# A change to a kernel

A Trainium2 kernel in raw Bass. Each change is traced through the code before it is run; then its result is given, and at the end why.

## The inputs

From the reference program:

~~~python
kernel_name = 'mk_gnn_resnorm_d1_gnn_r8_71a1ea'
~~~

The reference program's inputs, by name, type and shape:

~~~text
x: float32 [12500, 16]
src: int32 [400000]
dst: int32 [400000]
edge_attr_13: float32 [400000, 13]
L0_gnn_fnet_w1: float32 [13, 32]
L0_gnn_fnet_b1: float32 [32]
L0_gnn_fnet_w2: float32 [32, 256]
L0_gnn_fnet_b2: float32 [256]
L0_gnn_gru_w_ih: float32 [48, 16]
L0_gnn_gru_w_hh: float32 [48, 16]
L0_gnn_gru_b_ih: float32 [48]
L0_gnn_gru_b_hh: float32 [48]
~~~

## The kernel

This version passes the check below. Parts that the changes do not touch are left out, as marked.

~~~python
from contextlib import ExitStack
import concourse.bass as bass
from concourse import mybir
P = 128
BANK = 512
F32 = mybir.dt.float32
I32 = mybir.dt.int32
U32 = mybir.dt.uint32
ALU = mybir.AluOpType
ACT = mybir.ActivationFunctionType
AX_X = mybir.AxisListType.X
WIN = 12
SPAN = 160
XWIN = 64
TPB = 16
BPS = 4
TPS = TPB * BPS
HT = 8
HPB = TPB // HT
HPS = TPS // HT
QT = 4
QPB = TPB // QT
QPS = TPS // QT
TQ = TPB // 2
META = 16
QUADS = 4
# ... lines 27 to 33 stand in the diff
    SE = TPS * P
    EFR = ef_t.shape[1]
    HA = w2_oi.shape[0]
    HID = HA - 1
    WC = C * C
    CA = C + 1
    EDGE_TILES = 3125
    NBLK = NSUP * BPS
    NT = NSUP * TPS
    PAIRS = NSUP // 2
# ... lines 44 to 49 stand in the diff
    JW = BANK // P
# ... lines 51 to 56 stand in the diff
        if not isinstance(s, int) or s < NSUP - 1:
            return HT
        return max(0, min(HT, EDGE_TILES - (s * TPS + b * TPB + half * HT)))
# ... lines 60 to 77 stand in the diff
            return ctx.enter_context(nc.sbuf_tensor(name, shape, dt))
        def ps(name, shape):
            return ctx.enter_context(nc.psum_tensor(name, shape, F32))
        def sem(name):
            return ctx.enter_context(nc.semaphore(name))
        w1_sb = sb("w1_sb", [EFR, HT * HA])
        w2s = sb("w2s", [P, C, 2 * C])
        w2_sb = sb("w2_sb", [HA, WC])
# ... lines 86 to 90 left out
        iota = sb("iota", [P, SPAN])
# ... lines 92 to 105 left out
        ef = sb("ef", [EFR, 2, HPS, P])
        h_sb = sb("h_sb", [P, 2, TPS, HA])
        xg = sb("xg", [P, 2, TPS, CA])
        rel = sb("rel", [P, NT])
        fan = sb("fan", [P, 2, HT, CA, WIN])
# ... lines 111 to 114 left out
        place = sb("place", [GROUP, 2 * BPS, SPAN])
        acc_all = sb("acc_all", [P, N + SPAN])
# ... lines 117 to 120 left out
        h_x = sb("h_x", [P, HA])
        x_x = sb("x_x", [P, C])
        rel_x = sb("rel_x", [P, 1])
        h_xt = sb("h_xt", [HA, P])
# ... lines 125 to 131 stand in the diff
        off_b = acc_all[:, 0:NT]
# ... lines 133 to 138 stand in the diff
            "p (q j c) -> p q j c", q=QUADS, j=RJ)
        cent = fan[:].rearrange("p k a b c -> p (k a b c)")[0:RP, 0:QUADS * RJ * C].rearrange(
# ... lines 141 to 156 stand in the diff
        s_xrows = sem("s_xrows")
        s_fill = sem("s_fill")
        s_iota = sem("s_iota")
# ... lines 160 to 164 left out
        s_slot = sem("s_slot")
        s_rel = sem("s_rel")
# ... lines 167 to 172 stand in the diff
        s_fan = sem("s_fan")
        s_p = sem("s_p")
# ... lines 175 to 178 left out
        s_agg_t = sem("s_agg_t")
        s_place = sem("s_place")
        s_sc = sem("s_sc")
        s_add = sem("s_add")
        s_super = sem("s_super")
# ... lines 184 to 201 left out
        s_table = sem("s_table")
# ... lines 203 to 210 left out
        def node_rows(table, c):
            off, w, _, jn = STEPS[c]
            return table.rearrange("(q n) c -> q n c", q=QUADS)[:, off:off + w, :].rearrange(
                "q (p j) c -> p q (j c)", j=jn)
        def step_rows(t, c):
            _, _, j, jn = STEPS[c]
# ... lines 217 to 230 left out
        def is_first(i, par):
            return isinstance(i, int) and i == 0 and par == 0
        def is_last(i):
            return isinstance(i, int) and i == PAIRS
        def wait_pos(eng, s, value):
            if not (isinstance(value, int) and value <= 0):
                eng.wait_ge(s, value)
        @block.sync
        def _(sp):
            for rnd in range(ROUNDS):
                def emit(i, par, rnd=rnd):
                    sup = 2 * i + par
                    done = rnd * NSUP + sup - 1
                    buf, _ = ring(rnd, i, par)
                    wait_pos(sp, s_super, done)
                    sp.dma_start(idx[:, buf, :], src_tiles[bass.ds(sup * P, P), :]).then_inc(s_idx[buf], 16)
# ... lines 247 to 253 stand in the diff
            for c in range(NS):
                sp.dma_start(node_rows(out, c), step_rows(rows, c)).then_inc(s_out, 16)
            sp.wait_ge(s_out, 16 * NS)
            sp.wait_ge(s_table, 16 * NS * (ROUNDS - 1))
        @block.gpsimd
        def _(pool):
            pool.iota(lane[0:WIN, :], [[1, 1]], base=0, channel_multiplier=1,
# ... lines 261 to 275 stand in the diff
                    wait_pos(pool, s_super, rnd * NSUP + sup - 1)
# ... lines 277 to 286 stand in the diff
                for_supers(pool, emit)
                if rnd < ROUNDS - 1:
                    for c, (off, w, _, _) in enumerate(STEPS):
                        pool.wait_ge(s_norm, NS * rnd + c + 1)
                        nodes = acc[:, 0:N].rearrange("a (q n) -> a q n", q=QUADS)[:, :, off:off + w]
                        pool.memset(nodes, 0.0).then_inc(s_zero, 1)
                    pool.memset(acc[:, N:N + SPAN], 0.0).then_inc(s_zero, 1)
        @block.scalar
        def _(act):
            act.wait_ge(s_idx[0], 16)
            act.dma_start(dst_nat[0:NSUP, :], dst_rows).then_inc(s_dst, 16)
            act.wait_ge(s_fill, FILLED_NET)
            act.dma_start(w1_sb[:], w1_diag).then_inc(s_net, 16)
            for j in range(2):
                act.dma_start(w2s[j * XWIN:j * XWIN + HA, :, j * C:(j + 1) * C], w2_io).then_inc(s_net, 16)
            act.dma_start(w2_sb[:], w2_oi).then_inc(s_net, 16)
            act.dma_start(dst_sb, dst_tiles).then_inc(s_dst, 16)
            act.wait_ge(s_iota, 1)
# ... lines 305 to 312 left out
            act.dma_start(base_b, base_d.rearrange("s t -> (s t)").unsqueeze(0)
                          .to_broadcast([P, NT])).then_inc(s_meta, 16)
            act.dma_start(low_b[:], low_d.rearrange("s t -> (s t)").unsqueeze(0)
                          .to_broadcast([P, NBLK])).then_inc(s_meta, 16)
            act.dma_start(meta[:], meta_d.rearrange("s m -> (s m)").unsqueeze(0)).then_inc(s_meta, 16)
            for t in range(TQ):
                act.dma_start(slot_of[t * WIN:(t + 1) * WIN, :],
                              shift_d[t].rearrange("s g -> (s g)").unsqueeze(0)
                              .to_broadcast([WIN, NSUP * 2 * BPS])).then_inc(s_slot, 16)
            act.wait_ge(s_fill, FILLED_GRU)
            for q in range(QUADS):
# ... lines 324 to 327 left out
                act.dma_start(bias[h_of, :], gate_b).then_inc(s_gru, 16)
                act.dma_start(mh[h_of, :], x_t[:, q * Q:(q + 1) * Q]).then_inc(s_gru, 16)
# ... lines 330 to 336 stand in the diff
                bank = ps_p[k % 2][0:PROWS, 0:2 * CA * WIN].rearrange(
                    "p (u i n) -> p u i n", u=2, i=CA)[:, :, 0:ci, :]
                at = b * TQ + 2 * k
                act.copy(pev[0:PROWS, 0:ci, at:at + 2, :].rearrange("p i u n -> p u i n"),
                         bank).then_inc(s_pev, 1)
# ... lines 342 to 346 left out
            def keep_turned(rnd, sup):
                kinds = 2 if rnd == 0 else 1
                act.wait_ge(s_turn, sup + 1)
                act.copy(agg_t[:].rearrange("p g (a k c) -> p g a k c", a=3, k=1)[:, :, 0:2 * kinds - 1:2, 0, :],
                         ps_agg[0:GROUP, 2 * GROUP:2 * GROUP + kinds * P].rearrange(
                             "p (k g c) -> p g k c", k=kinds, c=C)).then_inc(s_agg_t, 1)
            def pack(rnd, c):
                off, w, _, _ = STEPS[c]
                if rnd == 0:
                    for q in range(0, QUADS, 2):
                        last = act.copy(inv_q[QS * q:QS * q + C, off:off + w],
                                        acc[CNT:CNT + C, q * Q + off:q * Q + off + w])
                    last.then_inc(s_cnt, 1)
                for q in range(QUADS):
                    last = act.copy(mh[QS * q:QS * q + C, off:off + w],
                                    acc[0:C, q * Q + off:q * Q + off + w])
                last.then_inc(s_pack, 1)
            def to_rows(rnd, c):
                k = rnd * NS + c + 1
                act.wait_ge(s_tr, k)
                act.copy(step_rows(rows, c), step_bank(c)).then_inc(s_rows, 1)
                act.wait_ge(s_rows, k)
# ... lines 369 to 374 stand in the diff
                    buf, _ = ring(rnd, i, par)
# ... lines 376 to 390 stand in the diff
                act.wait_ge(s_gru, 16 * GRU_LOADS)
                act.activation(warm[:], bias[:, 0:1], ACT.Sigmoid)
# ... lines 393 to 395 left out
                for c, (off, w, _, _) in enumerate(STEPS):
                    k = rnd * NS + c
# ... lines 398 to 411 left out
                if rnd < ROUNDS - 1:
                    to_rows(rnd, NS - 1)
            act.wait_ge(s_ln, 1)
            act.activation(stat[:, 2], stat[:, 1], ACT.Sqrt, bias=eps[0:RP, :],
                           scale=1.0 / C).then_inc(s_sd, 1)
        @block.tensor
        def _(pe):
            pe.wait_ge(s_net, 16 * NET_LOADS)
            def hidden(rnd, i, par, sup, k):
# ... lines 421 to 434 stand in the diff
                        for j in range(2):
                            t = 2 * j + u
                            last = pe.matmul(
                                ps_p[k % 2][j * XWIN:j * XWIN + HA, u * CA * WIN:u * CA * WIN + cols],
                                h_sb[:, buf, b * TPB + k * QT + t, :],
                                fan[:, k // 2, (k % 2) * QT + t].rearrange("p i n -> p (i n)")[:, 0:cols],
                                start=True, stop=True)
                    last.then_inc(s_p, 1)
            def aggregate(rnd, sup):
                pe.wait_ge(s_pev, (sup + 1) * QPS)
                pe.wait_ge(s_super, sup + 1)
                for i in range(C):
                    for b in range(BPS):
                        last = pe.matmul(ps_agg[b * 2 * C:(b + 1) * 2 * C, 0:GROUP], w2s[0:PROWS, i, :],
                                         pev[0:PROWS, i, b * TQ:(b + 1) * TQ, :].rearrange("p t n -> p (t n)"),
                                         start=(i == 0), stop=(i == C - 1))
                if rnd == 0:
                    for b in range(BPS):
                        last = pe.matmul(ps_agg[b * 2 * C:(b + 1) * 2 * C, GROUP:2 * GROUP], pick[0:PROWS, :],
                                         pev[0:PROWS, C, b * TQ:(b + 1) * TQ, :].rearrange("p t n -> p (t n)"),
                                         start=True, stop=True)
                last.then_inc(s_agg, 1)
            def turn(rnd, sup):
                pe.wait_ge(s_agg_sb, sup + 1)
                for kind in range(2 if rnd == 0 else 1):
                    lo = 2 * GROUP + kind * P
# ... lines 461 to 478 stand in the diff
            pe.wait_ge(s_meta, 48)
            pe.wait_ge(s_fill, FILLED_PSUM)
# ... lines 481 to 484 left out
            for rnd in range(ROUNDS):
                if rnd > 0:
                    pe.wait_ge(s_rows, NS * rnd)
                def emit(i, par, rnd=rnd):
                    s = 2 * i + par
                    sup = rnd * NSUP + s
                    buf, _ = ring(rnd, i, par)
                    pe.wait_ge(s_relu, (sup + 1) * HPS)
# ... lines 493 to 509 stand in the diff
                        with pe.Fori(0, BPS) as b:
                            n_x = pe.value_load(meta[0:1, bass.ds(s * META + BPS + b, 1)],
                                                min_val=0, max_val=N // XWIN + 1)
                            with pe.If(n_x > 0):
                                with pe.Fori(0, TPB):
                                    pe.reg_add(tiles_x, tiles_x, 1)
                                    pe.wait_ge(s_stage_x, tiles_x)
                                    pe.matmul(ps_x[0:HA, 0:P], h_x[:], ident[:],
                                              start=True, stop=True).then_inc(s_turn_x, 1)
                                    pe.wait_ge(s_ht_x, tiles_x)
                                    pe.matmul(ps_x[:, P:P + WC], h_xt[:], w2_sb[:],
                                              start=True, stop=True).then_inc(s_w_x, 1)
                                    with pe.Fori(0, n_x):
                                        pe.reg_add(sums_x, sums_x, 1)
                                        pe.wait_ge(s_hot_x, sums_x)
                                        pe.matmul(ps_x[0:CNT + C, P + WC:P + WC + XWIN], msg_x[:], hot_x[:],
                                                  start=True, stop=True).then_inc(s_sum_x, 1)
# ... lines 527 to 533 stand in the diff
                pe.wait_ge(s_agg_t, (rnd + 1) * NSUP)
                def transposes(c):
                    off, w, _, jn = STEPS[c]
                    pe.wait_ge(s_new, rnd * NS + c + 1)
                    if c >= 2:
                        pe.wait_ge(s_rows, rnd * NS + c - 1)
                    for j in range(jn):
                        col = TR_BANK0 + (c % 2) * BANK + j * P
                        nodes = mh[:, off:off + w].rearrange("c (p j) -> c j p", j=jn)[:, j, :]
                        last = pe.matmul(ps_all[0:RP, col:col + P], nodes, ident[:], start=True, stop=True)
                    last.then_inc(s_tr, 1)
# ... lines 545 to 561 left out
        def _(dve):
            links = [0]
            def link(ins):
                links[0] += 1
                ins.then_inc(s_link, 1)
                dve.wait_ge(s_link, links[0])
# ... lines 568 to 576 left out
            for j in range(2):
                dve.memset(pick[j * XWIN + HID:j * XWIN + HA, j * C:(j + 1) * C], 1.0)
            dve.drain().then_inc(s_fill, 1)
            dve.memset(eps[:], LN_EPS)
# ... lines 581 to 586 stand in the diff
            dve.tensor_reduce(lo_hi[:, 1, :], by_tile, AX_X, ALU.max).then_inc(s_tab, 1)
            dve.wait_ge(s_tab, 2)
            dve.tensor_reduce(low[:], lo_hi[:, 0, :].rearrange("s (b t) -> s b t", b=BPS),
                              AX_X, ALU.min).then_inc(s_tab, 1)
            dve.wait_ge(s_tab, 3)
            low_t = low[:].unsqueeze(2).to_broadcast([NSUP, BPS, TPB])
            def by_block(t):
                return t.rearrange("s (b t) -> s b t", b=BPS)
            dve.tensor_tensor(by_block(shift[:]), by_block(lo_hi[:, 0, :]), low_t,
                              ALU.subtract).then_inc(s_tab, 1)
            dve.tensor_tensor(by_block(far[:]), by_block(lo_hi[:, 1, :]), low_t,
                              ALU.subtract).then_inc(s_tab, 1)
            dve.tensor_tensor(over[:], lo_hi[:, 1, :], lo_hi[:, 0, :], ALU.subtract).then_inc(s_tab, 1)
# ... lines 600 to 610 left out
            dve.tensor_copy(meta_w[:, 0:BPS], low[:]).then_inc(s_tab, 1)
# ... lines 612 to 615 left out
            dve.tensor_reduce(meta_w[:, BPS:2 * BPS], by_block(far_i[:]), AX_X, ALU.max).then_inc(s_tab, 1)
# ... lines 617 to 623 left out
            link(dve.tensor_tensor(in_tiles(off_b), in_tiles(base_b),
                                   low_b[:].unsqueeze(2).to_broadcast([P, NBLK, TPB]), ALU.subtract))
            link(dve.tensor_scalar(out_b, off_b, float(SPAN - WIN) + 0.5, None, ALU.is_ge))
            link(dve.scalar_tensor_tensor(out=out_b, in0=rel[:], scalar=float(WIN) - 0.5, in1=out_b,
                                          op0=ALU.is_ge, op1=ALU.max))
            link(dve.scalar_tensor_tensor(out=off_b, in0=off_b, scalar=float(XWIN), in1=out_b,
                                          op0=ALU.add, op1=ALU.mult))
            link(dve.tensor_tensor(rel[:], rel[:], off_b, ALU.add))
            dve.memset(acc_all[0:CNT + C, :], 0.0)
            dve.memset(inv_all[:], 1.0)
            dve.wait_ge(s_slot, 16 * TQ)
# ... lines 635 to 641 stand in the diff
            sums_x = dve.alloc_register("sums_x")
            dve.reg_mov(sums_x, 0)
            start_x = dve.alloc_register("start_x")
            near = iota_ps[:, 0:WIN].unsqueeze(1).to_broadcast([P, HT, WIN])
            def one_hot(s, b, half):
                col = s * TPS + (b * TPB + half * HT)
                dve.tensor_tensor(hot[:, half], near,
                                  rel[:, bass.ds(col, HT)].unsqueeze(2).to_broadcast([P, HT, WIN]),
                                  ALU.is_equal).then_inc(s_hot, 1)
            def spread(rnd, i, par, sup, b, half):
                buf, _ = ring(rnd, i, par)
                at = b * TPB + half * HT
                ci = CA if rnd == 0 else C
# ... lines 655 to 676 stand in the diff
            for rnd in range(ROUNDS):
                if rnd > 0:
                    dve.wait_ge(s_zero, (NS + 1) * rnd)
                one_hot(0, 0, 0)
# ... lines 681 to 692 stand in the diff
                            elif b + 1 < BPS:
# ... lines 694 to 702 stand in the diff
                        dve.drain()
                        with dve.Fori(0, BPS) as b:
                            n_x = dve.value_load(meta[0:1, bass.ds(s * META + BPS + b, 1)],
                                                 min_val=0, max_val=N // XWIN + 1)
                            with dve.If(n_x > 0):
                                start = dve.value_load(meta[0:1, bass.ds(s * META + b, 1)],
                                                       min_val=0, max_val=N)
                                with dve.Fori(0, TPB) as t:
# ... lines 711 to 728 left out
                                    with dve.Fori(0, n_x):
# ... lines 730 to 736 left out
                                        at_x = dve.snap(start_x, min_val=0, max_val=N)
                                        window = acc[:, bass.ds(at_x, XWIN)]
                                        dve.tensor_tensor(window, window,
                                                          ps_x[0:CNT + C, P + WC:P + WC + XWIN], ALU.add)
                                        dve.drain()
                                        dve.reg_add(start_x, start_x, XWIN)
# ... lines 743 to 749 stand in the diff
                    both, inv = mh[:, off:off + w], inv_q[:, off:off + w]
                    if rnd == 0:
                        for q in range(1, QUADS, 2):
                            last = dve.tensor_copy(inv_q[QS * q:QS * q + C, off:off + w],
                                                   acc[CNT:CNT + C, q * Q + off:q * Q + off + w])
                        link(last)
                        dve.wait_ge(s_cnt, c + 1)
                        link(dve.tensor_scalar(inv, inv, 1.0, None, ALU.max))
                        link(dve.reciprocal(inv, inv))
                    dve.wait_ge(s_pack, rnd * NS + c + 1)
                    dve.tensor_tensor(both, both, inv, ALU.mult).then_inc(s_norm, 1)
                def before_n(c):
                    w = STEPS[c][1]
                    r, t = r_q[:, c % 2, 0:w], t_q[:, c % 2, 0:w]
                    dve.wait_ge(s_rz, rnd * NS + c + 1)
                    dve.wait_ge(s_gate, 2 * (rnd * NS + c + 1))
                    link(dve.scalar_tensor_tensor(out=t, in0=ps_all[:, HN_BANK:HN_BANK + w],
                                                  scalar=bias[:, 5:6], in1=r, op0=ALU.add, op1=ALU.mult))
                    dve.tensor_tensor(t, t, ps_all[:, IN_BANK:IN_BANK + w], ALU.add).then_inc(s_pre, 1)
                def new_h(c):
                    off, w, _, _ = STEPS[c]
                    z, t, n, h = z_q[:, c % 2, 0:w], t_q[:, c % 2, 0:w], n_q[:, c % 2, 0:w], mh[:, off:off + w]
                    dve.wait_ge(s_n, rnd * NS + c + 1)
                    link(dve.tensor_tensor(t, h, n, ALU.subtract))
                    link(dve.tensor_tensor(t, t, z, ALU.mult))
                    dve.tensor_tensor(h, n, t, ALU.add).then_inc(s_new, 1)
                def residual(c):
                    _, _, j, jn = STEPS[c]
                    y, d = step_rows(rows, c), step_rows(cent, c)
                    total, squares = (stat[:, m, :, j:j + jn] for m in range(2))
                    dve.wait_ge(s_tr, rnd * NS + c + 1)
                    dve.tensor_tensor(y, step_bank(c), step_rows(xrows, c), ALU.add).then_inc(s_rows, 1)
                    dve.wait_ge(s_rows, rnd * NS + c + 1)
# ... lines 783 to 791 left out
                if rnd == ROUNDS - 1:
                    dve.wait_ge(s_xrows, 16 * NS)
                    dve.wait_ge(s_table, 16 * NS * rnd)
# ... lines 795 to 808 left out
            dve.tensor_tensor(rows, cent, stat[:, 3].unsqueeze(3).to_broadcast([RP, QUADS, RJ, C]),
                              ALU.mult).then_inc(s_y, 1)
def kernel(x, src, dst, edge_attr_13, L0_gnn_fnet_w1, L0_gnn_fnet_b1, L0_gnn_fnet_w2, L0_gnn_fnet_b2,
# ... lines 812 to 815 left out
    def lay(a):
        return np.ascontiguousarray(a)
    N, C = x.shape
    E, FD = edge_attr_13.shape
    HID = L0_gnn_fnet_w1.shape[1]
    HA = HID + 1
    SE = TPS * P
    NSUP = -(-E // SE)
    def padded(a, fill):
        a = np.asarray(a)
        return np.concatenate([a, np.full((NSUP * SE - E,) + a.shape[1:], fill, a.dtype)])
    src_p, dst_p, ef_p = padded(src, 0), padded(dst, N), padded(edge_attr_13, 0)
    ef_rows = ef_p.reshape(NSUP, HPS, HT, P, FD).transpose(0, 2, 4, 1, 3).reshape(NSUP, HT * FD, HPS, P)
    ef_rows = np.concatenate([ef_rows, np.ones((NSUP, 1, HPS, P), ef_rows.dtype)], axis=1)
    w1_diag = np.zeros((HT * FD + 1, HT, HA), np.float32)
    for t in range(HT):
# ... lines 832 to 842 stand in the diff
        "w1_diag": lay(w1_diag.reshape(HT * FD + 1, HT * HA)),
        "w2_io": lay(w2_rows),
        "w2_oi": lay(w2_rows.transpose(0, 2, 1).reshape(HA, C * C)),
        "ih_t": lay(np.roll(np.asarray(L0_gnn_gru_w_ih).reshape(3, C, C), 1, axis=0).transpose(2, 0, 1)),
        "hh_t": lay(np.asarray(L0_gnn_gru_w_hh).reshape(3, C, C).transpose(2, 0, 1)),
        "gate_b": lay(np.concatenate([np.asarray(b).reshape(3, C) for b in
# ... lines 849 to 854 left out
    gnn_program(nc, out=out, **aps)
    r = run_bass_kernel_spmd(nc, [{"in_" + k: a for k, a in arrays.items()}], core_ids=[0])
    return r.results[0]["out_0"]
~~~

## The check

Each version is built for the chip and then run in the instruction-level simulator with its race detector on. The run must end, and the outputs must be finite and agree with the reference within bounds. A version can fail by a data race, a semaphore race, a deadlock, NaN or inf, wrong values, a read of memory that it has not written, or a refusal by the build. The simulator fills memory that was never written with NaN and refuses most reads of bytes that still belong to an earlier tile.

## Change 1, to the kernel above

~~~diff
--- before.py
+++ after.py
@@ -27,7 +27,16 @@
 QS = 32
 CNT = 32
 LN_EPS = 1e-5
-def gnn_program(nc, x, x_t, src_tiles, dst_rows, dst_tiles, ef_t, w1_diag, w2_io, w2_oi,
+BY_PE = (2, 1, 2, 1, 2, 1, 2, 1)
+BY_POOL = tuple(HT - n for n in BY_PE)
+TG = sum(BY_PE)
+AR = 25
+KB = 4
+I16 = mybir.dt.int16
+def pe_tiles(k):
+    first = sum(BY_PE[:k])
+    return range(first, first + BY_PE[k])
+def gnn_program(nc, x, x_t, src_tiles, src_pe_rows, src_pe_cols, dst_rows, dst_tiles, ef_t, w1_diag, w2_io, w2_oi,
                 ih_t, hh_t, gate_b, out):
     N, C = x.shape
     NSUP = dst_rows.shape[0]
@@ -44,6 +53,7 @@
     PROWS = XWIN + HA
     GROUP = TQ * WIN
     Q = N // QUADS
+    KP = N // (KB * AR)
     RP = 125
     RJ = Q // RP
     ROUNDS = 2
@@ -51,6 +61,7 @@
     STEPS = [(RP * j, RP * min(JW, RJ - j), j, min(JW, RJ - j)) for j in range(0, RJ, JW)]
     GW = RP * JW
     NS = len(STEPS)
+    assert KP * KB * AR == N and KP <= P
     assert NSUP % 2 == 1 and NSUP <= P and N % QUADS == 0 and Q % RP == 0 and C == 16
     assert (NSUP - 1) * TPS < EDGE_TILES <= NT and HA == 33
     def real_tiles(s, b, half):
@@ -60,18 +71,32 @@
     def ring(rnd, i, par):
         whole = rnd * NSUP + par
         return whole % 2, i + (whole // 2 + 1)
+    def pool_tiles(s, b, half):
+        if isinstance(s, int) and s == 0:
+            return HT
+        return min(BY_POOL[b * HPB + half], real_tiles(s, b, half))
     def landed(rnd, i, par, b, half):
         buf, use = ring(rnd, i, par)
-        short = 0
+        usual = BY_POOL[b * HPB + half]
+        more = 0
         for r in range(rnd + 1):
+            first_buf, _ = ring(r, 0, 0)
             last_buf, _ = ring(r, PAIRS, 0)
+            if first_buf == buf:
+                more += pool_tiles(0, b, half) - usual
             if last_buf == buf and (r < rnd or isinstance(i, int) and 2 * i + par == NSUP - 1):
-                short += HT - real_tiles(NSUP - 1, b, half)
-        return use * (16 * HT) - 16 * short
+                more += pool_tiles(NSUP - 1, b, half) - usual
+        return use * (16 * usual) + 16 * more
+    def keys_use(rnd, i, par):
+        buf, use = ring(rnd, i, par)
+        return use - sum(ring(r, 0, 0)[0] == buf for r in range(rnd + 1))
+    def pe_count(rnd, s, n):
+        return (rnd * (NSUP - 1) + s - 1) * TG + n
     table2 = nc.dram_tensor("h_rows", [N, C], F32, kind="Internal").ap()
     meta_d = nc.dram_tensor("meta_d", [NSUP, META], I32, kind="Internal").ap()
     base_d = nc.dram_tensor("base_d", [NSUP, TPS], F32, kind="Internal").ap()
     low_d = nc.dram_tensor("low_d", [NSUP, BPS], F32, kind="Internal").ap()
+    key_d = nc.dram_tensor("key_d", [NSUP, TG * P], I16, kind="Internal").ap()
     shift_d = nc.dram_tensor("shift_d", [TQ, NSUP, 2 * BPS], F32, kind="Internal").ap()
     with ExitStack() as ctx:
         def sb(name, shape, dt=F32):
@@ -125,7 +150,12 @@
         prod_x = sb("prod_x", [P, C, C])
         msg_x = sb("msg_x", [P, CNT + C])
         hot_x = sb("hot_x", [P, XWIN])
-        xrows = sb("xrows", [RP, QUADS, RJ, C])
+        table = sb("table", [P, KB, AR * C])
+        keys = sb("keys", [P, 2, TG * P], I16)
+        at_pe = sb("at_pe", [P, NSUP * TG])
+        src_hot = sb("src_hot", [P, 2, KB, P])
+        at_hot = sb("at_hot", [P, TG, AR])
+        picked = sb("picked", [P, 2, C, AR])
         stat = sb("stat", [RP, 4, QUADS, RJ])
         dst_nat = acc_all[:, 0:SE].bitcast(I32)
         base_b = acc_all[:, SE:SE + NT]
@@ -133,6 +163,12 @@
         out_b = acc_all[:, NT:2 * NT]
         dst_sb = inv_all[:].bitcast(I32)
         spare = pev[:].rearrange("p a b c -> p (a b c)")
+        xrows = table[:].rearrange("p k w -> p (k w)")[0:RP, 0:QUADS * RJ * C].rearrange(
+            "p (q j c) -> p q j c", q=QUADS, j=RJ)
+        src_row, whole_row, key_row = (spare[0:NSUP, m * TG * P:(m + 1) * TG * P] for m in range(3))
+        fan_all = fan[:].rearrange("p k a b c -> p (k a b c)")
+        src_col, whole_col, key_col = (fan_all[:, m * NSUP * TG:(m + 1) * NSUP * TG] for m in range(3))
+        key_out = src_row.bitcast(I16)[:, 0:TG * P]
         r_q, z_q, t_q, n_q = (spare[:, m * 2 * GW:(m + 1) * 2 * GW].rearrange("p (k w) -> p k w", k=2)
                               for m in range(4))
         rows = spare[0:RP, 8 * GW:8 * GW + QUADS * RJ * C].rearrange(
@@ -141,16 +177,18 @@
             "p (q j c) -> p q j c", q=QUADS, j=RJ)
         ps_all = ps("ps_all", [P, 8 * BANK])
         ps_p = [ps_all[:, b * BANK:(b + 1) * BANK] for b in (0, 1)]
-        ps_h = [ps_all[:, b * BANK:(b + 1) * BANK] for b in (2, 3)]
+        ps_h = ps_all[:, 2 * BANK:3 * BANK]
+        ps_g = [ps_all[:, b * BANK:b * BANK + AR * C] for b in (3, 6)]
         ps_agg = ps_all[:, 4 * BANK:5 * BANK]
         ps_x = ps_all[:, 4 * BANK:5 * BANK]
         iota_ps = ps_all[:, 7 * BANK:7 * BANK + SPAN]
         hot = ps_all[:, 7 * BANK + SPAN:7 * BANK + SPAN + 2 * HT * WIN].rearrange(
             "p (k t n) -> p k t n", k=2, n=WIN)
+        iota_key = ps_all[:, 7 * BANK + 480:7 * BANK + 480 + KB]
         R_BANK, Z_BANK, IN_BANK, HN_BANK, TR_BANK0 = (BANK * b for b in range(5))
         I_N, R, Z, H_N = range(4)
         def ps_window(b):
-            return ps_all[:, (5 + b // 2) * BANK + (b % 2) * SPAN:(5 + b // 2) * BANK + (b % 2 + 1) * SPAN]
+            return ps_all[:, 5 * BANK + (b % 2) * SPAN:5 * BANK + (b % 2 + 1) * SPAN]
         s_net = sem("s_net")
         s_gru = sem("s_gru")
         s_dst = sem("s_dst")
@@ -167,6 +205,16 @@
         s_ef = [sem(f"s_ef{k}") for k in range(2)]
         s_idx = [sem(f"s_idx{k}") for k in range(2)]
         s_xg = [[[sem(f"s_xg{k}_{b}_{f}") for f in range(HPB)] for b in range(BPS)] for k in range(2)]
+        s_src = sem("s_src")
+        s_key = sem("s_key")
+        s_key_d = sem("s_key_d")
+        s_keys = [sem(f"s_keys{k}") for k in range(2)]
+        s_node = sem("s_node")
+        s_at_hot = sem("s_at_hot")
+        s_src_hot = sem("s_src_hot")
+        s_g = sem("s_g")
+        s_picked = sem("s_picked")
+        s_xg_pe = sem("s_xg_pe")
         s_h = sem("s_h")
         s_relu = sem("s_relu")
         s_hot = sem("s_hot")
@@ -247,7 +295,25 @@
                     wait_pos(sp, s_h, done * HPS)
                     sp.dma_start(ef[:, buf], ef_t[bass.ds(sup, 1)].rearrange("a r k e -> r (a k) e")).then_inc(
                         s_ef[buf], 16)
+                    if is_first(i, par) and rnd == 0:
+                        sp.dma_start(src_row.bitcast(I32), src_pe_rows).then_inc(s_src, 16)
+                        sp.dma_start(src_col.bitcast(I32), src_pe_cols).then_inc(s_src, 16)
+                        sp.dma_start(table[0:KP].rearrange("p k w -> p (k w)"),
+                                     x.rearrange("(p n) c -> p (n c)", p=KP)).then_inc(s_node, 16)
+                        sp.wait_ge(s_key, 1)
+                        sp.dma_start(key_d, key_out).then_inc(s_key_d, 16)
+                        sp.wait_ge(s_key_d, 16)
+                    if not is_last(i):
+                        sp.dma_start(keys[:, 1 - buf, :],
+                                     key_d[bass.ds(sup + 1, 1), :].to_broadcast([P, TG * P])).then_inc(
+                                         s_keys[1 - buf], 16)
                 for_supers(sp, emit)
+                if rnd < ROUNDS - 1:
+                    sp.wait_ge(s_table, 16 * NS)
+                    sp.wait_ge(s_g, (NSUP - 1) * TG)
+                    sp.dma_start(table[0:KP].rearrange("p k w -> p (k w)"),
+                                 table2.rearrange("(p n) c -> p (n c)", p=KP)).then_inc(s_node, 16)
+            sp.wait_ge(s_g, ROUNDS * (NSUP - 1) * TG)
             for c in range(NS):
                 sp.dma_start(step_rows(xrows, c), node_rows(x, c)).then_inc(s_xrows, 16)
             sp.wait_ge(s_y, 1)
@@ -261,15 +327,17 @@
                       allow_small_or_imprecise_dtypes=True).then_inc(s_iota, 1)
             pool.iota(iota[:], [[1, SPAN]], base=0, channel_multiplier=0,
                       allow_small_or_imprecise_dtypes=True).then_inc(s_iota, 1)
+            pool.iota(picked[:, 0, 0, 0:KB], [[AR, KB]], base=0, channel_multiplier=AR * KB,
+                      allow_small_or_imprecise_dtypes=True).then_inc(s_iota, 1)
             pool.memset(ident[:], 0.0)
             pool.drain()
             pool.affine_select(out=ident[:], in_=ident[:], compare_op=ALU.not_equal, fill=1.0, base=0,
                                pattern=[[-1, P]], channel_multiplier=1).then_inc(s_ident, 1)
             for rnd in range(ROUNDS):
-                table = x if rnd == 0 else table2
+                rows_of = x if rnd == 0 else table2
                 if rnd > 0:
                     pool.wait_ge(s_table, 16 * NS * rnd)
-                def emit(i, par, rnd=rnd, table=table):
+                def emit(i, par, rnd=rnd, rows_of=rows_of):
                     sup = 2 * i + par
                     buf, use = ring(rnd, i, par)
                     pool.wait_ge(s_idx[buf], 16 * use)
@@ -277,10 +345,10 @@
                     pool.nop(nofuse=True)
                     for b in range(BPS):
                         for half in range(HPB):
-                            for t in range(real_tiles(sup, b, half)):
+                            for t in range(pool_tiles(sup, b, half)):
                                 at = b * TPB + half * HT + t
                                 pool.indirect_dma_start(
-                                    out=xg[:, buf, at, 0:C], out_offset=None, in_=table,
+                                    out=xg[:, buf, at, 0:C], out_offset=None, in_=rows_of,
                                     in_offset=bass.IndirectOffsetOnAxis(
                                         ap=idx[:, buf, at:at + 1].bitcast(U32), axis=0),
                                 ).then_inc(s_xg[buf][b][half], 16)
@@ -330,7 +398,7 @@
             def relu(sup, buf, k):
                 act.wait_ge(s_h, sup * HPS + k + 1)
                 act.activation(h_sb[:, buf, k * HT:(k + 1) * HT, :].rearrange("p t k -> p (t k)"),
-                               ps_h[k % 2][:, 0:HT * HA], ACT.Relu).then_inc(s_relu, 1)
+                               ps_h[:, 0:HT * HA], ACT.Relu).then_inc(s_relu, 1)
             def keep_products(rnd, quad, b, k):
                 ci = CA if rnd == 0 else C
                 act.wait_ge(s_p, quad + 1)
@@ -369,6 +437,7 @@
                 act.dma_start(node_rows(table2, c), step_rows(rows, c)).then_inc(s_table, 16)
             for k in range(HPS):
                 relu(0, 0, k)
+            act.wait_ge(s_key_d, 16)
             for rnd in range(ROUNDS):
                 def emit(i, par, rnd=rnd):
                     sup = rnd * NSUP + 2 * i + par
@@ -376,15 +445,15 @@
                     for b in range(BPS):
                         if b == 0 and not is_first(i, par):
                             keep_agg(rnd, sup - 1)
-                        for k in range(QPB):
-                            keep_products(rnd, sup * QPS + b * QPB + k, b, k)
-                        if b == 1 and not is_first(i, par):
-                            keep_turned(rnd, sup - 1)
-                        if not (is_last(i) and rnd == ROUNDS - 1):
-                            if b == 0:
-                                wait_pos(act, s_super, sup)
-                            for k in range(HPB):
-                                relu(sup + 1, 1 - buf, b * HPB + k)
+                        for half in range(HPB):
+                            for k in range(half * QPB // HPB, (half + 1) * QPB // HPB):
+                                keep_products(rnd, sup * QPS + b * QPB + k, b, k)
+                            if b == 1 and half == 1 and not is_first(i, par):
+                                keep_turned(rnd, sup - 1)
+                            if not (is_last(i) and rnd == ROUNDS - 1):
+                                if b == 0 and half == 0:
+                                    wait_pos(act, s_super, sup)
+                                relu(sup + 1, 1 - buf, b * HPB + half)
                 for_supers(act, emit)
                 keep_agg(rnd, rnd * NSUP + NSUP - 1)
                 keep_turned(rnd, rnd * NSUP + NSUP - 1)
@@ -421,14 +490,22 @@
                 buf, use = ring(rnd, i, par)
                 if k == 0:
                     pe.wait_ge(s_ef[buf], 16 * use)
-                wait_pos(pe, s_relu, sup * HPS + k - 1)
-                pe.matmul(ps_h[k % 2][:, 0:HT * HA], ef[:, buf, k, :], w1_sb[:],
+                wait_pos(pe, s_relu, sup * HPS + k)
+                pe.matmul(ps_h[:, 0:HT * HA], ef[:, buf, k, :], w1_sb[:],
                           start=True, stop=True).then_inc(s_h, 1)
-            def products(rnd, sup, buf, b):
+            def gather_rows(rnd, s, k):
+                for n in pe_tiles(k):
+                    count = pe_count(rnd, s, n)
+                    pe.wait_ge(s_src_hot, count + 1)
+                    wait_pos(pe, s_picked, count - 1)
+                    for kb in range(KB):
+                        last = pe.matmul(ps_g[n % 2], src_hot[0:KP, n % 2, kb, :], table[0:KP, kb, :],
+                                         start=(kb == 0), stop=(kb == KB - 1))
+                    last.then_inc(s_g, 1)
+            def products(rnd, sup, buf, b, half):
                 cols = (CA if rnd == 0 else C) * WIN
-                for k in range(QPB):
-                    if k % 2 == 0:
-                        pe.wait_ge(s_fan, sup * HPS + b * HPB + k // 2 + 1)
+                pe.wait_ge(s_fan, sup * HPS + b * HPB + half + 1)
+                for k in range(half * QPB // HPB, (half + 1) * QPB // HPB):
                     quad = sup * QPS + b * QPB + k
                     wait_pos(pe, s_pev, quad - 1)
                     for u in range(2):
@@ -461,18 +538,17 @@
                     last = pe.matmul(ps_agg[0:GROUP, lo:lo + P], agg_sb[:, kind, :], ident[:],
                                      start=True, stop=True)
                 last.then_inc(s_turn, 1)
-            def scatter(rnd, sup):
+            def scatter(rnd, sup, pair):
                 rows_out = CNT + C if rnd == 0 else C
-                pe.wait_ge(s_agg_t, sup + 1)
-                pe.wait_ge(s_place, sup + 1)
-                for b in range(BPS):
-                    if b % 2 == 0:
-                        wait_pos(pe, s_add, sup * BPS - BPS + b + 2)
+                if pair == 0:
+                    pe.wait_ge(s_agg_t, sup + 1)
+                    pe.wait_ge(s_place, sup + 1)
+                wait_pos(pe, s_add, sup * BPS + 2 * pair)
+                for b in (2 * pair, 2 * pair + 1):
                     for j in range(2):
                         last = pe.matmul(ps_window(b)[0:rows_out, :], agg_t[:, 2 * b + j, 0:rows_out],
                                          place[:, 2 * b + j, :], start=(j == 0), stop=(j == 1))
-                    if b % 2 == 1:
-                        last.then_inc(s_sc, 1)
+                last.then_inc(s_sc, 1)
             for k in range(HPS):
                 hidden(0, 0, 0, 0, k)
             pe.wait_ge(s_ident, 1)
@@ -493,17 +569,21 @@
                     for b in range(BPS):
                         if b == 0 and not is_first(i, par):
                             aggregate(rnd, sup - 1)
-                        products(rnd, sup, buf, b)
-                        if b == 1 and not is_first(i, par):
-                            turn(rnd, sup - 1)
-                        if b == 2 and not is_first(i, par):
-                            scatter(rnd, sup - 1)
-                        if not (is_last(i) and rnd == ROUNDS - 1):
-                            for k in range(HPB):
-                                if is_last(i):
-                                    hidden(rnd + 1, 0, 0, sup + 1, b * HPB + k)
-                                else:
-                                    hidden(rnd, i + par, 1 - par, sup + 1, b * HPB + k)
+                        for half in range(HPB):
+                            if b == 3 and half == 1 and not is_first(i, par):
+                                scatter(rnd, sup - 1, 1)
+                            products(rnd, sup, buf, b, half)
+                            if b == 1 and half == 1 and not is_first(i, par):
+                                turn(rnd, sup - 1)
+                            if b == 2 and half == 1 and not is_first(i, par):
+                                scatter(rnd, sup - 1, 0)
+                            if not is_last(i):
+                                hidden(rnd, i + par, 1 - par, sup + 1, b * HPB + half)
+                                if is_first(i, par) and b == 0 and half == 0:
+                                    pe.wait_ge(s_node, 16 * (rnd + 1))
+                                gather_rows(rnd, s + 1, b * HPB + half)
+                            elif rnd < ROUNDS - 1:
+                                hidden(rnd + 1, 0, 0, sup + 1, b * HPB + half)
                     more = pe.value_load(meta[0:1, bass.ds(s * META + 2 * BPS, 1)],
                                          min_val=0, max_val=N // XWIN + 1)
                     with pe.If(more > 0):
@@ -527,7 +607,8 @@
                 for_supers(pe, emit)
                 aggregate(rnd, rnd * NSUP + NSUP - 1)
                 turn(rnd, rnd * NSUP + NSUP - 1)
-                scatter(rnd, rnd * NSUP + NSUP - 1)
+                scatter(rnd, rnd * NSUP + NSUP - 1, 0)
+                scatter(rnd, rnd * NSUP + NSUP - 1, 1)
                 pe.wait_ge(s_gru, 16 * GRU_LOADS)
                 if rnd < ROUNDS - 1:
                     pe.wait_ge(s_relu, (rnd + 1) * NSUP * HPS + HPS)
@@ -581,6 +662,17 @@
             dve.memset(msg_x[:], 1.0)
             dve.memset(xg[:, :, :, C:CA], 1.0)
             dve.memset(agg_t[:], 0.0)
+            dve.wait_ge(s_src, 32)
+            def key_of(key, src, whole):
+                link(dve.tensor_scalar(whole.bitcast(I32), src.bitcast(I32), 0.5, 1.0 / AR, ALU.add, ALU.mult))
+                link(dve.tensor_scalar(key, whole.bitcast(I32), float(AR), None, ALU.mult))
+                link(dve.tensor_tensor(whole, src.bitcast(I32), key, ALU.subtract))
+                link(dve.tensor_scalar(whole, whole, 0.0, float(AR), ALU.is_lt, ALU.mult))
+                link(dve.tensor_tensor(key, key, whole, ALU.subtract))
+            key_of(key_row, src_row, whole_row)
+            dve.tensor_copy(key_out, key_row).then_inc(s_key, 1)
+            key_of(key_col, src_col, whole_col)
+            dve.tensor_tensor(at_pe[:], src_col.bitcast(I32), key_col, ALU.subtract)
             dve.wait_ge(s_dst, 32)
             by_tile = dst_nat[0:NSUP, :].rearrange("s (t e) -> s t e", t=TPS)
             dve.tensor_reduce(lo_hi[:, 0, :], by_tile, AX_X, ALU.min).then_inc(s_tab, 1)
@@ -635,7 +727,8 @@
             dve.wait_ge(s_lane, 16 * (TQ - 1))
             link(dve.tensor_scalar(slot_of[:], slot_of[:], lane[:, 0:1], None, ALU.add))
             dve.drain()
-            dve.wait_ge(s_iota, 2)
+            dve.wait_ge(s_iota, 3)
+            dve.tensor_copy(iota_key, picked[:, 0, 0, 0:KB])
             link(dve.tensor_copy(iota_ps, iota[:]))
             tiles_x = dve.alloc_register("tiles_x")
             dve.reg_mov(tiles_x, 0)
@@ -655,22 +748,52 @@
                 dve.wait_ge(s_hot, sup * HPS + b * HPB + half + 1)
                 wait_pos(dve, s_p, sup * QPS + (b * HPB + half - 1) * (QPB // HPB))
                 dve.wait_ge(s_xg[buf][b][half], landed(rnd, i, par, b, half))
+                if not is_first(i, par):
+                    dve.wait_ge(s_xg_pe, pe_count(rnd, 2 * i + par, sum(BY_PE[:b * HPB + half + 1])))
                 dve.tensor_tensor(fan[:, half, :, 0:ci, :],
                                   xg[:, buf, at:at + HT, 0:ci].unsqueeze(3).to_broadcast([P, HT, ci, WIN]),
                                   hot[:, half].unsqueeze(2).to_broadcast([P, HT, ci, WIN]),
                                   ALU.mult).then_inc(s_fan, 1)
+            def rows_hot(rnd, s):
+                wait_pos(dve, s_picked, pe_count(rnd, s, 0))
+                dve.tensor_tensor(at_hot[:], iota_ps[:, 0:AR].unsqueeze(1).to_broadcast([P, TG, AR]),
+                                  at_pe[:, bass.ds(s * TG, TG)].unsqueeze(2).to_broadcast([P, TG, AR]),
+                                  ALU.is_equal).then_inc(s_at_hot, 1)
+            def src_hots(rnd, i, par, s, k):
+                buf, use = ring(rnd, i, par)
+                if k == 0:
+                    dve.wait_ge(s_keys[buf], 16 * keys_use(rnd, i, par))
+                for n in pe_tiles(k):
+                    dve.tensor_tensor(src_hot[:, n % 2],
+                                      keys[:, buf, n * P:(n + 1) * P].unsqueeze(1).to_broadcast([P, KB, P]),
+                                      iota_key.unsqueeze(2).to_broadcast([P, KB, P]),
+                                      ALU.is_equal).then_inc(s_src_hot, 1)
+            def pick_rows(rnd, s, k):
+                if k == 0:
+                    dve.wait_ge(s_at_hot, rnd * (NSUP - 1) + s)
+                for n in pe_tiles(k):
+                    dve.wait_ge(s_g, pe_count(rnd, s, n) + 1)
+                    wait_pos(dve, s_xg_pe, pe_count(rnd, s, n) - 1)
+                    dve.tensor_tensor(picked[:, n % 2], ps_g[n % 2].rearrange("p (a c) -> p c a", a=AR),
+                                      at_hot[:, n].unsqueeze(1).to_broadcast([P, C, AR]),
+                                      ALU.mult).then_inc(s_picked, 1)
+            def keep_rows(rnd, s, buf, k):
+                for n in pe_tiles(k):
+                    at = k * HT + BY_POOL[k] + n - sum(BY_PE[:k])
+                    dve.wait_ge(s_picked, pe_count(rnd, s, n) + 1)
+                    dve.tensor_reduce(xg[:, buf, at, 0:C], picked[:, n % 2], AX_X, ALU.add).then_inc(s_xg_pe, 1)
             def places(s, sup):
                 wait_pos(dve, s_sc, 2 * sup)
                 dve.tensor_tensor(place[:], iota_ps[0:GROUP].unsqueeze(1).to_broadcast([GROUP, 2 * BPS, SPAN]),
                                   slot_of[:, bass.ds(s * 2 * BPS, 2 * BPS)].unsqueeze(2).to_broadcast(
                                       [GROUP, 2 * BPS, SPAN]),
                                   ALU.is_equal).then_inc(s_place, 1)
-            def add_windows(rnd, s, sup):
+            def add_windows(rnd, s, sup, pair):
                 rows_out = CNT + C if rnd == 0 else C
-                for b in range(BPS):
+                for b in (2 * pair, 2 * pair + 1):
                     start = dve.value_load(meta[0:1, bass.ds(s * META + b, 1)], min_val=0, max_val=N)
                     if b % 2 == 0:
-                        dve.wait_ge(s_sc, 2 * sup + b // 2 + 1)
+                        dve.wait_ge(s_sc, 2 * sup + pair + 1)
                     wait_pos(dve, s_add, sup * BPS + b)
                     window = acc[0:rows_out, bass.ds(start, SPAN)]
                     dve.tensor_tensor(window, window, ps_window(b)[0:rows_out, :], ALU.add).then_inc(s_add, 1)
@@ -681,12 +804,10 @@
                 def emit(i, par, rnd=rnd):
                     s = 2 * i + par
                     sup = rnd * NSUP + s
+                    buf, _ = ring(rnd, i, par)
                     for b in range(BPS):
-                        if b == 1 and not is_first(i, par):
-                            places(s - 1, sup - 1)
-                        if b == 3 and not is_first(i, par):
-                            add_windows(rnd, s - 1, sup - 1)
                         for half in range(HPB):
+                            k = b * HPB + half
                             spread(rnd, i, par, sup, b, half)
                             if half + 1 < HPB:
                                 one_hot(s, b, half + 1)
@@ -694,9 +815,27 @@
                                 one_hot(s, b + 1, 0)
                             elif not is_last(i):
                                 one_hot(s + 1, 0, 0)
+                            if k > 0:
+                                if not is_last(i):
+                                    pick_rows(rnd, s + 1, k - 1)
+                            elif not is_first(i, par):
+                                pick_rows(rnd, s, HPS - 1)
+                            if not is_last(i):
+                                if k == 0:
+                                    rows_hot(rnd, s + 1)
+                                src_hots(rnd, i + par, 1 - par, s + 1, k)
+                            if k > 0:
+                                if not is_last(i):
+                                    keep_rows(rnd, s + 1, 1 - buf, k - 1)
+                            elif not is_first(i, par):
+                                keep_rows(rnd, s, buf, HPS - 1)
+                            if not is_first(i, par):
+                                if b == 1 and half == 0:
+                                    places(s - 1, sup - 1)
+                                if b == 3:
+                                    add_windows(rnd, s - 1, sup - 1, half)
                     more = dve.value_load(meta[0:1, bass.ds(s * META + 2 * BPS, 1)],
                                           min_val=0, max_val=N // XWIN + 1)
-                    buf, _ = ring(rnd, i, par)
                     with dve.If(more > 0):
                         dve.wait_ge(s_relu, (sup + 1) * HPS)
                         dve.memset(rel_x[:], 0.0)
@@ -743,7 +882,8 @@
                     dve.drain().then_inc(s_super, 1)
                 for_supers(dve, emit)
                 places(NSUP - 1, rnd * NSUP + NSUP - 1)
-                add_windows(rnd, NSUP - 1, rnd * NSUP + NSUP - 1)
+                add_windows(rnd, NSUP - 1, rnd * NSUP + NSUP - 1, 0)
+                add_windows(rnd, NSUP - 1, rnd * NSUP + NSUP - 1, 1)
                 dve.drain().then_inc(s_end, 1)
                 def mean(c):
                     off, w, _, _ = STEPS[c]
@@ -832,11 +972,15 @@
         w1_diag[t * FD:(t + 1) * FD, t, 0:HID] = np.asarray(L0_gnn_fnet_w1)
         w1_diag[HT * FD, t, 0:HID] = np.asarray(L0_gnn_fnet_b1)
         w1_diag[HT * FD, t, HID] = 1.0
+    src_pe = src_p.reshape(NSUP, HPS, HT, P)
+    src_pe = np.concatenate([src_pe[:, k, BY_POOL[k]:] for k in range(HPS)], axis=1)
     w2_rows = np.concatenate([np.asarray(L0_gnn_fnet_w2), np.asarray(L0_gnn_fnet_b2)[None, :]]).reshape(HA, C, C)
     arrays = {
         "x": lay(x),
         "x_t": lay(np.asarray(x).T),
         "src_tiles": lay(src_p.reshape(NSUP, TPS, P).transpose(0, 2, 1).reshape(NSUP * P, TPS)),
+        "src_pe_rows": lay(src_pe.reshape(NSUP, TG * P)),
+        "src_pe_cols": lay(src_pe.transpose(2, 0, 1).reshape(P, NSUP * TG)),
         "dst_rows": lay(dst_p.reshape(NSUP, SE)),
         "dst_tiles": lay(dst_p.reshape(-1, P).T),
         "ef_t": lay(ef_rows),
~~~

### Trace

1. Hunks in order.
- Constants: `BY_PE` (sum `TG`=12), `BY_POOL`, `AR`=25, `KB`=4, and two new inputs.
- `KP = N // 100`, `pool_tiles`, a new `landed`, `keys_use`, `pe_count`, DRAM `key_d`.
- SBUF: `table`, `keys`, `at_pe`, `src_hot`, `at_hot`, `picked`; `xrows` becomes a view of `table`; key scratch goes in `spare` and `fan`.
- PSUM: `ps_h` only in bank 2, `ps_g` in banks 3 and 6, all windows in bank 5, `iota_key` in bank 7.
- Ten semaphore names are added.
- sp: source and table loads, the `key_d` write, `keys` loads; between rounds, waits on `s_table` and `s_g` and a table reload.
- pool: third iota, fewer gathers. act: single-bank relu, `s_key_d` wait, halves interleaved.
- pe: `gather_rows`, `products` by half, `scatter` by pair.
- dve: `key_of`, `rows_hot`, `src_hots`, `pick_rows`, `keep_rows`, placement and additions moved.
- host: `src_pe` arrays.

2. Sizes. `TPS`=64 and `EDGE_TILES`=3125 give `NSUP`=49, `PAIRS`=24. `base_b` ends at column 8192+3136=11328 of `acc_all`; with N 12500, KP=125, RJ=25. `xrows` needs 4·25·16=1600 elements and `table` has 4·400=1600. `spare` has about 17·32·12=6528 elements, against 3·1536=4608. `fan` has 3264, against 3·588=1764. SBUF growth is 6144+2352+4096+1200+3200=16992 bytes; several allocations are left out, so no total can be formed.

3. PSUM. Is a bank shared wrongly? `ps_g` holds 400 of 512 columns. `hot` ends at 160+192=352 and `iota_key` is at 480..483. Two windows end at 320. Pair 1 reuses pair 0's windows, closed by `wait_pos(pe, s_add, sup * BPS + 2 * pair)`. `ps_h` is single, closed by `wait_pos(pe, s_relu, sup * HPS + k)`. PE reuses a `ps_g` bank after `wait_pos(pe, s_picked, count - 1)`, so tile n-2 has been read. Each DVE op has at most one PSUM tensor input: `iota_key` with `keys`, `ps_g` with `at_hot`.

4. Key arithmetic. Does `key_of` depend on the rounding of the int32 write? For src=37, 37.5/25=1.5 gives 1 or 2. With 2, key=50, the difference is -13, and the key drops to 25. With 1 it stays at 25. Either way `at_pe` is 12. The iota value 100p+25kb matches the table layout `(p n) c -> p (n c)`, and 12475 fits int16.

5. Scratch reuse. `key_out` lies over `src_row`, whose last read is linked before the copy. ACT could write `pev` over it while sp's DMA still reads, but `act.wait_ge(s_key_d, 16)` precedes the loop. `fan` scratch is used by DVE itself before its first `spread`.

6. `keys` counts. Round 0, s=1: buf 1, use 1, count 1. s=2: buf 0, use 2 minus 1. s=48: 25-1=24. Round 1, s=1: whole=50, buf 0, use 26 minus 1=25, following the 24 loads of s=2..48. The counts agree. Overwrite: sp at super s waits for `s_super` >= s-1, so super s-2, which used keys of s-1, is done.

7. Steady-state order of DVE and PE. At k, DVE runs `spread` k, `pick_rows` k-1, `src_hots` k, `keep_rows` k-1. PE runs `products` k, `hidden` k, `gather_rows` k. `src_hot` is overwritten only after `pick_rows` saw `s_g` for every earlier tile. At super s, `spread` with k=7 needs the twelfth row, kept at k=0 of the same super; `spread` with k=0 needs two rows, kept in super s-1. No cycle here. In super 0 the PE waits for `s_node` 16; that load is issued by sp before `sp.wait_ge(s_key, 1)`.

8. `landed`. Round 0, super 0, k=0: usual 6, more 2, so 16·6+32=128, the eight gathers. Super 2: 2·96+32=224=128+96. Correct. The last super has 53 real tiles, and `min(BY_POOL[...], real_tiles(...))` handles k=6 (5) and k=7 (0).

9. Round boundary on sp. After `for_supers(sp, emit)` of round 0 come `sp.wait_ge(s_table, 16 * NS)` and `sp.wait_ge(s_g, (NSUP - 1) * TG)`. The second needs 576; gathers for s=48 are issued during super 47, so it is reachable. Is the first reachable before sp does anything for round 1?

10. Who needs a round 1 load early? In the last super of round 0 (i=24), PE takes the branch `elif rnd < ROUNDS - 1: hidden(rnd + 1, 0, 0, sup + 1, b * HPB + half)`. With b=0, half=0 this has k=0 and executes `pe.wait_ge(s_ef[buf], 16 * use)`. `ring(1, 0, 0)`: whole=49, buf=1, use=24+1=25, so it waits for `s_ef[1]` >= 400.

11. Who increments `s_ef[1]`? Only sp's `sp.dma_start(ef[:, buf], ef_t[bass.ds(sup, 1)]...)` with `s_ef[buf]` appears. In round 0, buf 1 holds odd supers 1..47: 24 loads, value 384. The 25th is emitted by sp in round 1 with i=0, par=0, after the new waits in program order. Before the change sp went straight from round 0's loop to that emission, guarded only by `s_super` >= 48 and `s_h` >= 384.

12. Who satisfies `s_table` >= 16·NS? ACT's `act.dma_start(node_rows(table2, c), step_rows(rows, c)).then_inc(s_table, 16)` publishes new node rows. `rows` is filled by `to_rows`, which waits for `s_tr`. PE increments `s_tr` in `transposes`, after `for_supers(pe, emit)`, the last `aggregate`, `turn` and both `scatter` calls. PE cannot reach it while stopped inside super 48 by step 10.

13. Can another path break the cycle? ACT in super 48 runs `relu(sup + 1, ...)`, which waits for `s_h` of the blocked `hidden`, so ACT stops as well. DVE stops soon after at waits on `s_p`. The body of `for_supers` is left out, but the `is_last(i)` test and the `use` arithmetic fix the last super and the missing load. `s_table` has no printed increment in round 0 other than the row store.

14. Other places. The final `xrows` load waits for all `s_g`, so it does not overwrite a table in use. PE waits for `s_node` 32 in round 1 before gathering, so the reload itself is protected; only its position blocks.

15. Weighing. The early data paths close. A certain cycle stands at the end of round 0: sp waits for `s_table`, which needs the GRU output; PE needs `ef` for round 1's first super before it can finish round 0; that load sits behind sp's wait. It does not depend on the schedule. The forecast is a deadlock.

Verdict before the run: it deadlocks (chance of passing: 3 in 100).

### Result

The version deadlocked.

~~~text
DeadlockException: Deadlock detected!
simulate(): machine quiescent with 25 timeline(s) still parked — deadlock:
  core 0 I-1050: parked on SemWait { wait: SyncWait { sync_type: semaphore, id: 167, ant_name: Some("s_norm"), wait_mode: sem_ge_imm, wait_value: Some(1), wait_reg: None }, receive_overhead_ns: 35 }
  core 0 I-126: parked on SemWait { wait: SyncWait { sync_type: semaphore, id: 176, ant_name: Some("s_table"), wait_mode: sem_ge_imm, wait_value: Some(112), wait_reg: None }, receive_overhead_ns: 0 }
  core 0 I-2294: parked on SemWait { wait: SyncWait { sync_type: semaphore, id: 144, ant_name: Some("s_h"), wait_mode: sem_ge_imm, wait_value: Some(393), wait_reg: None }, receive_overhead_ns: 8 }
[cut]
~~~

## Trying a fix

Steps 9 to 12 found this cycle. `s_table` 112 is sp's new boundary wait, 16·7. `s_h` 393 = 49·8+1 is ACT's first relu for round 1, and `s_norm` 1 is Pool's zeroing wait. PE's own line is cut. The reload must follow round 1's first `ef` load.

~~~diff
--- before.py
+++ after.py
@@ -308,10 +308,10 @@
                                      key_d[bass.ds(sup + 1, 1), :].to_broadcast([P, TG * P])).then_inc(
                                          s_keys[1 - buf], 16)
+                    if is_first(i, par) and rnd > 0:
+                        sp.wait_ge(s_table, 16 * NS * rnd)
+                        sp.wait_ge(s_g, rnd * (NSUP - 1) * TG)
+                        sp.dma_start(table[0:KP].rearrange("p k w -> p (k w)"),
+                                     table2.rearrange("(p n) c -> p (n c)", p=KP)).then_inc(s_node, 16)
                 for_supers(sp, emit)
-                if rnd < ROUNDS - 1:
-                    sp.wait_ge(s_table, 16 * NS)
-                    sp.wait_ge(s_g, (NSUP - 1) * TG)
-                    sp.dma_start(table[0:KP].rearrange("p k w -> p (k w)"),
-                                 table2.rearrange("(p n) c -> p (n c)", p=KP)).then_inc(s_node, 16)
             sp.wait_ge(s_g, ROUNDS * (NSUP - 1) * TG)
             for c in range(NS):
~~~

Round 1's first `idx`, `ef` and `keys` loads now need only `s_super` 48 and `s_h` 384, so PE can finish round 0 and ACT can raise `s_table` to 112. The reload still waits for `s_g` 576, and PE needs it only at `s_node` 32 in round 1's first super. Super 1's loads follow it and are needed only in round 1. No count or space changes. The remaining risk is a fault in round 1 that the deadlock hid. Chance of passing: 85 in 100.

The patched version passed the check.

The pass confirms that the deadlock is gone and that no second fault stood behind it in the build or the simulator; the patched version was not run on a chip. The patch cures the fault and keeps both waits before the reload. Against the kernel before the change, it gives up an overlap between the rounds: super 1's loads in round 1 now queue behind the row store that `s_table` counts. No other place needs mending.

## Why change 1 failed

The deciding rule comes from the code: an in-order queue cannot issue a load that stands behind its own unmet wait. Before the change, sp had no wait between the rounds. It went straight from round 0's loop to round 1's first `ef` load, guarded only by `s_super` and `s_h`, which DVE and PE could raise without that load. A chip would hang too; not run.

The trace in hindsight. The trace's forecast was right, and steps 9 to 12 decided it; they hold. Step 13 rested on the unprinted body of `for_supers`, and the space total in step 2 stayed open; the deadlock at the predicted waits bears out the first, and the pass of the patched version shows that the space suffices for the build and the simulator. The patched version keeps the key arithmetic, bank layout and `landed` counts that steps 3 to 8 closed.

To carry over. When a wait is added between rounds on a queue that also issues prefetches, check whether any engine whose progress is needed to satisfy it, directly or through another engine, first needs a load queued behind that wait.
